# A change to a kernel

A Trainium2 kernel in raw Bass. Each change is traced through the code before it is run; then its result is given, and at the end why.

## The inputs

From the reference program:

~~~python
kernel_name = 'mk_macaron_d1_jaxref_r8_39bb2c'
~~~

The reference program's inputs, by name, type and shape:

~~~text
L0_attn_x: float32 [4, 1024, 128]
L0_attn_norm_scale: float32 [128]
L0_attn_conv_w: float32 [128, 1, 4]
L0_attn_conv_b: float32 [128]
L0_attn_in_proj_w: float32 [128, 384]
L0_attn_dt_bias: float32 [128]
L0_attn_head_mix: float32 [16, 16]
L0_attn_out_proj_w: float32 [128, 128]
L0_ffn_gate_w: float32 [128, 8]
L0_ffn_w1: float32 [8, 128, 512]
L0_ffn_b1: float32 [8, 512]
L0_ffn_w2: float32 [8, 512, 128]
L0_ffn_b2: float32 [8, 128]
~~~

## The kernel

This version passes the check below. Parts that the changes do not touch are left out, as marked.

~~~python
from contextlib import ExitStack
import concourse.bass as bass
from concourse import mybir
ALU = mybir.AluOpType
ACT = mybir.ActivationFunctionType
F32 = mybir.dt.float32
F32R = mybir.dt.float32r
U32 = mybir.dt.uint32
AX_X = mybir.AxisListType.X
P = 128
HALF = 512
CHUNK = 32
LN_EPS, RMS_EPS = 1e-5, 1e-6
XN_MAX = 60000.0
# ... lines 15 to 21 stand in the diff
    "dve": {"stats": 0, "normalise": 9, "widen": 10, "split_z": 22, "route": 15, "coef": 26,
            "split_w1": 24, "bias": 31, "scale_w2": 31},
    "pool": {"rstd": 2},
# ... lines 25 to 33 stand in the diff
    "pool": {"rms": 30, "affine": 31},
    "sp": {"store": 8},
}
def macaron_kernel(nc, x, wpack, gate_w, proj, vecs, rope, out):
    B, N, D = x.shape
    E = gate_w.shape[1]
    F = (wpack.shape[2] - 1) // (2 + 1 / P)
    F = int(round(F))
    FT = F // P
    NT = N // P
# ... lines 44 to 46 left out
    PASSES = 2 * B
# ... lines 48 to 52 left out
    assert D == P and N == 2 * HALF and PACK == 2 * F + FT + 1
    H = vecs.shape[1] - 4 - 3
    DH = D // H
    with ExitStack() as ctx:
        def sb(name, shape, dt=F32):
            return ctx.enter_context(nc.sbuf_tensor(name, shape, dt))
        def sem(name):
            return ctx.enter_context(nc.semaphore(name))
        hid_ps = ctx.enter_context(nc.psum_tensor("hid_ps", [P, 2, N], F32))
        y_ps = ctx.enter_context(nc.psum_tensor("y_ps", [P, N], F32))
        aux_ps = ctx.enter_context(nc.psum_tensor("aux_ps", [P, N], F32))
        xt = sb("xt", [P, B, NT, D])
        ident = sb("ident", [P, P])
# ... lines 66 to 72 stand in the diff
        rope_sb = sb("rope_sb", [P, 2, N])
        head_eye = sb("head_eye", [P, DH])
        mix_sb = sb("mix_sb", [P, H, DH])
        in_chunk = sb("in_chunk", [P, N])
        cum_cap = sb("cum_cap", [P, NCH])
        w_sb = sb("w_sb", [P, 2, TOP, PACK])
        f_stat = sb("f_stat", [P, NT, 6])
# ... lines 80 to 82 left out
        f_tok = sb("f_tok", [P, NT, D])
# ... lines 84 to 101 left out
        m_var = sb("m_var", [P, 2, NT])
        m_inv = sb("m_inv", [P, 2, NT])
        m_gain = sb("m_gain", [P, NT])
        m_shift = sb("m_shift", [P, NT])
        m_tok = sb("m_tok", [P, NT, D])
        PAD = 3
        xs = sb("xs", [P, PAD + N])
# ... lines 109 to 115 stand in the diff
        alpha = sb("alpha", [P, N])
        small = sb("small", [P, 2, NCH])
        small_e = sb("small_e", [P, 2, NCH])
        cumd = sb("cumd", [P, NCH])
        ncd = sb("ncd", [P, NCH])
        carry = sb("carry", [P, NCH])
        carry_p = sb("carry_p", [P, NCH])
        va = sb("va", [P, N])
        vb = sb("vb", [P, N])
        u = sb("u", [P, N])
        state = sb("state", [P, N])
        gated = sb("gated", [P, N])
# ... lines 128 to 131 left out
        x_in = [sem(f"x_in{b}") for b in range(B)]
        x_in_tail = sem("x_in_tail")
        proj_in, rope_in, small_in, vecs_in = sem("proj_in"), sem("rope_in"), sem("small_in"), sem("vecs_in")
        w1_head_in, w1_head_hi, w1_head_lo = sem("w1_head_in"), sem("w1_head_hi"), sem("w1_head_lo")
        w1_in = [[sem(f"w1_in{i}_{k}") for k in range(TOP)] for i in range(2)]
        w2_in = [sem(f"w2_in{i}") for i in range(2)]
        out_done = sem("out_done")
        made_ident, made_const, made_proj, made_mix = (
            sem("made_ident"), sem("made_const"), sem("made_proj"), sem("made_mix"))
        f_stats_step, f_aggr_done = sem("f_stats_step"), sem("f_aggr_done")
        f_var_eps, f_rstd_done, f_norm_done = sem("f_var_eps"), sem("f_rstd_done"), sem("f_norm_done")
        f_rstd_head, zwide_up = sem("f_rstd_head"), sem("zwide_up")
        f_turned, zt_ready, zwide_ready = sem("f_turned"), sem("zt_ready"), sem("zwide_ready")
        logits_up, logits_read, top_ready = sem("logits_up"), sem("logits_read"), sem("top_ready")
        index_ready, diff_ready, tanh_ready, coef_ready = (
            sem("index_ready"), sem("diff_ready"), sem("tanh_ready"), sem("coef_ready"))
        zhi_ready, zlo_ready = sem("zhi_ready"), sem("zlo_ready")
        w1_hi_ready, w1_lo_ready = sem("w1_hi_ready"), sem("w1_lo_ready")
        w2_hi_ready, w2_lo_ready = sem("w2_hi_ready"), sem("w2_lo_ready")
        hid_hi_ready, hid_lo_ready = sem("hid_hi_ready"), sem("hid_lo_ready")
        bias2a_ready, bias2_ready, w2_scaled = sem("bias2a_ready"), sem("bias2_ready"), sem("w2_scaled")
        hid_up, hid_ready, hid_used = sem("hid_up"), sem("hid_ready"), sem("hid_used")
        yt_ready, y_turned, x_updated = sem("yt_ready"), sem("y_turned"), sem("x_updated")
        m_stats_step, m_aggr_done, m_pool_step = sem("m_stats_step"), sem("m_aggr_done"), sem("m_pool_step")
        m_affine_ready, m_norm_done, x_plus_h = sem("m_affine_ready"), sem("m_norm_done"), sem("x_plus_h")
        m_turned, xs_ready, xs_clipped, conv_step = (
            sem("m_turned"), sem("xs_ready"), sem("xs_clipped"), sem("conv_step"))
        silu_tanh, silu_done = sem("silu_tanh"), sem("silu_done")
        silu_hi_done, silu_lo_done, proj_hi_ready = sem("silu_hi_done"), sem("silu_lo_done"), sem("proj_hi_ready")
        dt_up, dt_exp, dt_ln, dt_done = sem("dt_up"), sem("dt_exp"), sem("dt_ln"), sem("dt_done")
        decay_sum, decay_done, dstep_done, first_done = (
# ... lines 163 to 170 stand in the diff
            sem("gate_up"), sem("gate_tanh"), sem("heads_up"), sem("gated_done"), sem("out_up"), sem("x_mixed"))
# ... lines 172 to 178 stand in the diff
            return sum(by_parts(s) for s in range(slot + 1))
# ... lines 180 to 189 stand in the diff
            if offset_by_parts is None:
                offset_by_parts = offset
            return [s for s in range(PASSES * SLOTS)
                    if tick == TICKS * s + (offset_by_parts if by_parts(s) else offset)]
        def split_at(tick, offset):
            return [s for s in slot_at(tick, offset) if by_parts(s)]
        block = ctx.enter_context(nc.Block())
        @block.sync
        def _(sp):
            def load_x(b):
                sp.dma_start(xt[:, b, :, :], x[b].rearrange("(t p) d -> p t d", p=P)).then_inc(x_in[b], 16)
            def load_experts(q):
# ... lines 202 to 206 left out
                for k in range(TOP):
                    e = sp.value_load(top_i[0:1, k:k + 1], min_val=0, max_val=E - 1)
                    src.append(wpack[bass.ds(e, 1), :, :].rearrange("e p n -> p (e n)"))
# ... lines 210 to 222 left out
            for tick in range(LAST):
                for q in after_pass(tick, AFTER["sp"]["store"]):
                    if q >= B:
                        for i, tiles in enumerate(parts_of(q, NT)):
                            sp.wait_ge(x_updated, 2 * q + (2 if q < PASSES - 1 else 1 + i))
                            sp.dma_start(out[q - B].rearrange("(t p) d -> p t d", p=P)[:, tiles, :],
                                         xt[:, q - B, tiles, :]).then_inc(out_done, 16)
                for q in before_pass(tick, BEFORE["sp"]["load"]):
                    load_experts(q)
            sp.wait_ge(out_done, 16 * (B + 1))
        @block.gpsimd
        def _(pool):
            nc.gpsimd.memset(ident[:, :], 0.0).then_inc(made_ident, 1)
            pool.wait_ge(made_ident, 1)
            nc.gpsimd.affine_select(out=ident[:, :], in_=ident[:, :], compare_op=ALU.not_equal, fill=1.0,
# ... lines 238 to 244 left out
            pool.dma_start(proj_sb[:, :, :], proj.rearrange("p (k n) -> p k n", n=P)).then_inc(proj_in, 16)
            pool.dma_start(rope_sb[:, :, :], rope.rearrange("k p n -> p k n")).then_inc(rope_in, 16)
            def rstd_of(q, tiles, step, done):
                nc.gpsimd.tensor_scalar(f_ve[:, tiles], f_mv[:, tiles, 1], LN_EPS, None, ALU.add).then_inc(f_var_eps, 1)
                pool.wait_ge(f_var_eps, step)
                nc.gpsimd.tensor_tensor(f_rstd[:, tiles], f_ve[:, tiles], neg_half[:, 0, tiles],
                                        ALU.pow).then_inc(done, 1)
            def pass_rstd(q):
                if q == 0:
                    pool.wait_ge(f_aggr_done, NT // 2)
                    rstd_of(q, slice(0, NT // 2), 1, f_rstd_head)
                    pool.wait_ge(f_aggr_done, NT)
                    rstd_of(q, slice(NT // 2, NT), 2, f_rstd_done)
                else:
                    pool.wait_ge(f_aggr_done, NT * (q + 1))
                    pool.wait_ge(f_norm_done, NT * q)
                    rstd_of(q, slice(0, NT), q + 2, f_rstd_done)
            def mixer_rms(b):
                pool.wait_ge(m_aggr_done, NT * (b + 1))
                nc.gpsimd.tensor_scalar(m_var[:, 0, :], m_mv[:, :, 1], LN_EPS, None, ALU.add).then_inc(m_pool_step, 1)
                nc.gpsimd.tensor_scalar(m_var[:, 1, :], m_mv[:, :, 1], 1.0 + RMS_EPS, LN_EPS * RMS_EPS,
                                        ALU.mult, ALU.add).then_inc(m_pool_step, 1)
# ... lines 267 to 271 left out
            def mixer_affine(b):
# ... lines 273 to 276 left out
                nc.gpsimd.tensor_tensor(m_shift[:, :], m_mv[:, :, 0], m_inv[:, 0, :],
                                        ALU.mult).then_inc(m_pool_step, 1)
                pool.wait_ge(m_pool_step, POOL_STEPS * b + 4)
                nc.gpsimd.tensor_scalar(m_shift[:, :], m_shift[:, :], -1.0, None,
                                        ALU.mult).then_inc(m_affine_ready, 1)
# ... lines 282 to 287 left out
            before, after = BEFORE["pool"], AFTER["pool"]
            for tick in range(LAST):
                for q in before_pass(tick, before["rstd"], 2):
                    pass_rstd(q)
                for b in mixer_at(tick, after["rms"]):
                    mixer_rms(b)
                for b in mixer_at(tick, after["affine"]):
                    mixer_affine(b)
        @block.scalar
        def _(act):
            def turn_z(q):
# ... lines 299 to 302 left out
                nc.scalar.activation(f_feat, aux_ps[:, :], ACT.Copy, accum_out=zsum[:, :]).then_inc(zt_ready, 1)
                act.wait_ge(zt_ready, q + 1)
                if q >= 2:
                    act.wait_ge(hid_up, SLOTS * (q - 1))
                nc.scalar.activation(z_hi[:, q % 2, :], f_feat, ACT.Copy).then_inc(zhi_ready, 1)
            def read_logits(q):
# ... lines 309 to 311 left out
                logits = aux_ps[:, 0:E] if q else y_ps[:, HALF:HALF + E]
                nc.scalar.activation(logit[:, :], logits, ACT.Copy).then_inc(logits_read, 1)
# ... lines 314 to 316 left out
            def split_w1(q):
                if q >= 2:
                    act.wait_ge(hid_up, SLOTS * (q - 1))
                for k in range(TOP):
                    head = P if q == 0 and k == 0 else 0
                    if head:
                        act.wait_ge(w1_head_in, 16)
                        nc.scalar.activation(w1_hi[:, 0, 0, 0:head], w_sb[:, 0, 0, 0:head],
                                             ACT.Copy).then_inc(w1_head_hi, 1)
                    act.wait_ge(w1_in[q % 2][k], 16 * (q // 2 + 1))
                    nc.scalar.activation(w1_hi[:, q % 2, k, head:], w_sb[:, q % 2, k, head:F],
                                         ACT.Copy).then_inc(w1_hi_ready, 1)
            def gelu(slot):
                q, t = divmod(slot, SLOTS)
# ... lines 331 to 333 left out
                k, f = divmod(t, FT)
# ... lines 335 to 337 left out
            def split_hid(slot):
# ... lines 339 to 341 left out
                nc.scalar.activation(hid_hi[:, slot % 2, :], hid[:, slot % HBUF, :],
                                     ACT.Copy).then_inc(hid_hi_ready, 1)
            def split_w2(q):
# ... lines 345 to 349 left out
                for k in range(TOP if n else 0):
                    nc.scalar.activation(w2_hi[:, q % 2, k, 0:n], w_sb[:, q % 2, k, W2_AT:W2_AT + n], ACT.Copy,
                                         scale=coef[:, q % 2, k:k + 1]).then_inc(w2_hi_ready, 1)
            def pass_out(q):
# ... lines 354 to 356 left out
                for i, cols in enumerate(parts_of(q, N)):
                    act.wait_ge(hid_used, SLOTS * (q + 1) + i)
                    nc.scalar.activation(yt[:, cols], y_ps[:, cols], ACT.Identity,
                                         bias=bias2[:, q % 2, :]).then_inc(yt_ready, 1)
            def mixer_scale(b):
# ... lines 362 to 364 left out
                nc.scalar.activation(xs[:, PAD:], aux_ps[:, :], ACT.Copy, scale=norm_scale).then_inc(xs_ready, 1)
# ... lines 366 to 382 left out
            def mixer_silu_hi(b):
                act.wait_ge(silu_done, b + 1)
                if b:
                    act.wait_ge(gate_up, b)
                nc.scalar.activation(silu_hi[:, :], silu[:, :], ACT.Copy).then_inc(silu_hi_done, 1)
            def mixer_dt(b):
                nc.scalar.preload_act_table_set("natural_log_exp_and_others")
                act.wait_ge(dt_up, b + 1)
                if b:
                    act.wait_ge(u_ready, b)
                nc.scalar.activation(dt_t[:, :], aux_ps[:, :], ACT.Exp, bias=dt_bias).then_inc(dt_exp, 1)
# ... lines 394 to 399 stand in the diff
                if b:
                    act.wait_ge(final_done, b)
                nc.scalar.activation(alpha[:, :], dstep[:, :], ACT.Exp).then_inc(alpha_exp, 1)
                act.wait_ge(first_done, b + 1)
                act.wait_ge(small_done, b + 1)
                nc.scalar.activation(small_e[:, :, :], small[:, :, :], ACT.Exp).then_inc(small_exp, 1)
                nc.scalar.preload_act_table_set("gelu_and_others")
            def mixer_gate(b):
                act.wait_ge(gate_up, b + 1)
                if b:
                    act.wait_ge(out_up, 2 * b)
                nc.scalar.activation(gated[:, :], aux_ps[:, :], ACT.Tanh, scale=0.5).then_inc(gate_tanh, 1)
# ... lines 412 to 420 left out
            act.wait_ge(made_const, 6)
            before, after = BEFORE["act"], AFTER["act"]
            for tick in range(LAST):
                for slot in slot_at(tick, 0):
                    gelu(slot)
                if tick == 1:
# ... lines 427 to 433 stand in the diff
                    mixer_silu(b)
                for q in after_pass(tick, after["out"]):
                    pass_out(q)
                for q in before_pass(tick, before["turn"]):
                    turn_z(q)
                for q in before_pass(tick, before["logits"]):
                    read_logits(q)
                for q in before_pass(tick, before["tanh"]):
                    top_tanh(q)
                for q in before_pass(tick, before["split_w1"]):
                    split_w1(q)
                for q in before_pass(tick, before["split_w2"]):
                    split_w2(q)
                for b in mixer_at(tick, after["scale"]):
                    mixer_scale(b)
                for b in mixer_at(tick, after["residual"]):
                    mixer_residual(b)
                for b in mixer_at(tick, after["tap"]):
                    mixer_tap(b)
                for b in mixer_at(tick, after["silu_hi"]):
# ... lines 454 to 459 stand in the diff
                    mixer_gate(b)
        @block.tensor
        def _(pe):
            def up(slot):
                q, t = divmod(slot, SLOTS)
                k, f = divmod(t, FT)
# ... lines 466 to 473 left out
                rows = slice(f * P, (f + 1) * P)
                hi, lo = w1_hi[:, q % 2, k, rows], w1_lo[:, q % 2, k, rows]
                for w, z, first, end in ((hi, z_hi, True, False), (hi, z_lo, False, False), (lo, z_hi, False, True)):
                    if t == 0 and z is z_lo:
                        pe.wait_ge(zlo_ready, q + 1)
                    if slot == 0 and w is lo:
                        pe.wait_ge(w1_head_lo, 1)
                    elif (slot == 1 or f == 0) and w is lo:
                        pe.wait_ge(w1_lo_ready, TOP * q + k + 1)
                    for h in range(2):
                        cols = slice(h * HALF, (h + 1) * HALF)
                        last = nc.tensor.matmul(hid_ps[:, slot % 2, cols], w, z[:, q % 2, cols],
                                                start=first, stop=end)
                last.then_inc(hid_up, 1)
            def down(slot):
                q, t = divmod(slot, SLOTS)
                k, f = divmod(t, FT)
# ... lines 491 to 496 left out
                if by_parts(slot):
                    rows = slice(f * P, (f + 1) * P)
                    hi, lo = w2_hi[:, q % 2, k, rows], w2_lo[:, q % 2, k, rows]
                    h_hi, h_lo = hid_hi[:, slot % 2, :], hid_lo[:, slot % 2, :]
                    terms = [(hi, h_hi, hid_hi_ready), (lo, h_hi, None), (hi, h_lo, hid_lo_ready)]
# ... lines 502 to 505 left out
                for i, (wt, src, ready) in enumerate(terms):
                    if ready:
                        pe.wait_ge(ready, split_slots(slot))
                    for half in range(2):
                        cols = slice(half * HALF, (half + 1) * HALF)
                        end = i == len(terms) - 1
                        last = nc.tensor.matmul(y_ps[:, cols], wt, src[:, cols], start=t == 0 and i == 0,
                                                stop=t == SLOTS - 1 and end)
                        if slot == PASSES * SLOTS - 1 and end and half == 0:
                            last.then_inc(hid_used, 1)
                last.then_inc(hid_used, 1)
            last_reader = []
            def take_aux(*reader):
                before = last_reader.pop() if last_reader else None
                last_reader.append(reader)
                def free(half):
                    if before and (half == 0 or before[2] > before[1]):
                        pe.wait_ge(before[0], before[1 + half])
                return free
            def turn(tiles, free, tile_ready, before):
                for t in range(NT):
                    if t % (NT // 2) == 0:
                        free(t // (NT // 2))
                    pe.wait_ge(tile_ready, before + t + 1)
                    last = nc.tensor.transpose(aux_ps[:, t * P:(t + 1) * P], tiles(t), ident[:, :])
                return last
            def pre_norm(q):
                free = take_aux(zt_ready, q + 1, q + 1)
                turn(lambda t: f_tok[:, t, :], free, f_norm_done, NT * q).then_inc(f_turned, 1)
            def pre_route(q):
                pe.wait_ge(zwide_ready, q + 1)
                free = take_aux(logits_read, q + 1, q + 1)
                free(0)
                free(1)
                nc.tensor.matmul(aux_ps[:, 0:E], zsum_wide[:, :], gate_sb[:, :],
                                 start=True, stop=True).then_inc(logits_up, 1)
            def post(q):
                free = take_aux(x_updated, 2 * q + 1, 2 * q + 2)
                pe.wait_ge(yt_ready, q + 1)
                for half in range(2):
                    free(half)
                    if q == PASSES - 1:
                        pe.wait_ge(yt_ready, q + 1 + half)
                    for t in range(half * NT // 2, (half + 1) * NT // 2):
                        cols = slice(t * P, (t + 1) * P)
                        last = nc.tensor.transpose(aux_ps[:, cols], yt[:, cols], ident[:, :])
                    last.then_inc(y_turned, 1)
            def mixer_norm(b):
                free = take_aux(xs_ready, b + 1, b + 1)
                turn(lambda t: m_tok[:, t, :], free, m_norm_done, NT * b).then_inc(m_turned, 1)
            def project_silu(b, w, free, done, by_half):
                if w == 0:
                    pe.wait_ge(silu_hi_done, b + 1)
                    if b == 0:
                        pe.wait_ge(made_proj, 3)
                for half in range(2):
                    free(half)
                    cols = slice(half * HALF, (half + 1) * HALF)
                    for wt, z, first, end in ((proj_hi, silu_hi, True, False), (proj_lo, silu_hi, False, False),
                                              (proj_hi, silu_lo, False, True)):
                        if w == 0 and half == 0 and z is silu_lo:
                            pe.wait_ge(silu_lo_done, b + 1)
                        last = nc.tensor.matmul(aux_ps[:, cols], wt[:, w, :], z[:, cols], start=first, stop=end)
                    if by_half or half == 1:
                        last.then_inc(done, 1)
            def mixer_dt(b):
# ... lines 572 to 581 stand in the diff
                    pe.wait_ge(made_mix, 1)
                free = take_aux(gated_done, 2 * b + 1, 2 * b + 2)
                for half in range(2):
                    free(half)
                    cols = slice(half * HALF, (half + 1) * HALF)
                    nc.tensor.matmul(aux_ps[:, cols], mix_sb[:, :, :].rearrange("p m d -> p (m d)"),
                                     state[:, cols], start=True, stop=True).then_inc(heads_up, 1)
            def mixer_out(b):
                free = take_aux(x_mixed, 2 * b + 1, 2 * b + 2)
                for half in range(2):
                    free(half)
# ... lines 593 to 599 stand in the diff
            for t in range(NT):
                pe.wait_ge(f_norm_done, t + 1)
                last = nc.tensor.matmul(y_ps[:, 0:P], f_tok[:, t, :], ones[:, :], start=t == 0, stop=t == NT - 1)
            last.then_inc(zwide_up, 1)
            pe.wait_ge(small_in, 16)
            pe.wait_ge(zwide_ready, 1)
            nc.tensor.matmul(y_ps[:, HALF:HALF + E], zsum_wide[:, :], gate_sb[:, :],
# ... lines 607 to 611 left out
            before, after = BEFORE["pe"], AFTER["pe"]
            for tick in range(LAST):
                for slot in slot_at(tick, 0):
                    up(slot)
                for slot in slot_at(tick, SLOT["down"], SLOT["down_parts"]):
                    down(slot)
                for q in after_pass(tick, after["turn_y"]):
                    post(q)
                for q in before_pass(tick, before["norm"]):
                    pre_norm(q)
                for q in before_pass(tick, before["route"]):
                    pre_route(q)
                for b in mixer_at(tick, after["norm"]):
                    mixer_norm(b)
                for b in mixer_at(tick, after["dt"]):
# ... lines 627 to 634 stand in the diff
                    mixer_heads(b)
                for b in mixer_at(tick, after["out"]):
                    mixer_out(b)
        @block.vector
        def _(dve):
            V = nc.vector
            def pass_stats(q):
                b = q % B
                if q < B:
                    dve.wait_ge(x_in[b], 16)
                else:
                    dve.wait_ge(x_mixed, 2 * (b + 1))
# ... lines 647 to 656 left out
            def pass_normalise(q):
# ... lines 658 to 661 left out
                for t in range(NT):
# ... lines 663 to 666 left out
                    V.tensor_scalar(f_tok[:, t, :], xt[:, q % B, t, :], f_mv[:, t, 0:1], f_rstd[:, t:t + 1],
                                    ALU.subtract, ALU.mult).then_inc(f_norm_done, 1)
# ... lines 669 to 687 left out
            def widen_sum(q):
                dve.wait_ge(zt_ready, q + 1)
                if q:
                    dve.wait_ge(logits_up, q)
                V.tensor_scalar(zsum_wide[:, :], ones[:, :], zsum[:, 0:1], None, ALU.mult).then_inc(zwide_ready, 1)
            def route(q):
                dve.wait_ge(logits_read, q + 1)
# ... lines 695 to 702 left out
            def coefficients(q):
                dve.wait_ge(tanh_ready, q + 1)
                for k in range(TOP):
                    V.tensor_scalar(coef[:, q % 2, k:k + 1], top_t[:, :], 0.25 if k == 0 else -0.25, 0.25,
                                    ALU.mult, ALU.add).then_inc(coef_ready, 1)
            def scale_w2(q):
# ... lines 709 to 711 left out
                for k in range(TOP):
                    if n:
                        dve.wait_ge(w2_hi_ready, TOP * sum(split_of(p) > 0 for p in range(q)) + k + 1)
                        V.scalar_tensor_tensor(w2_lo[:, q % 2, k, 0:n], w_sb[:, q % 2, k, W2_AT:W2_AT + n],
                                               coef[:, q % 2, k:k + 1], w2_hi[:, q % 2, k, 0:n].bitcast(F32),
                                               ALU.mult, ALU.subtract).then_inc(w2_lo_ready, 1)
                    if n < F:
                        w2 = w_sb[:, q % 2, k, W2_AT + n:W2_AT + F]
                        V.tensor_scalar(w2, w2, coef[:, q % 2, k:k + 1], None, ALU.mult).then_inc(w2_scaled, 1)
# ... lines 721 to 726 left out
            def out_bias(q):
# ... lines 728 to 730 left out
                V.tensor_scalar(bias2a[:, :], b2[0], coef[:, q % 2, 0:1], None, ALU.mult).then_inc(bias2a_ready, 1)
                dve.wait_ge(bias2a_ready, q + 1)
                V.scalar_tensor_tensor(bias2[:, q % 2, :], b2[1], coef[:, q % 2, 1:2], bias2a[:, :],
                                       ALU.mult, ALU.add).then_inc(bias2_ready, 1)
            def update_x(q):
                xb = xt[:, q % B, :, :].rearrange("p t d -> p (t d)")
                for half in range(2):
                    cols = slice(half * HALF, (half + 1) * HALF)
                    dve.wait_ge(y_turned, 2 * q + 1 + half)
                    V.tensor_tensor(xb[:, cols], aux_ps[:, cols], xb[:, cols], ALU.add).then_inc(x_updated, 1)
            def mixer_stats(b):
                dve.wait_ge(x_updated, 2 * (b + 1))
# ... lines 743 to 749 left out
            def mixer_normalise(b):
# ... lines 751 to 754 left out
                for t in range(NT):
                    V.tensor_scalar(m_tok[:, t, :], xt[:, b, t, :], m_mv[:, t, 0:1], m_inv[:, 1, t:t + 1],
                                    ALU.subtract, ALU.mult).then_inc(m_norm_done, 1)
            def mixer_clip(b):
                dve.wait_ge(xs_ready, b + 1)
                V.tensor_scalar(xs[:, PAD:], xs[:, PAD:], XN_MAX, -XN_MAX, ALU.min, ALU.max).then_inc(xs_clipped, 1)
            def mixer_conv(b, k):
                dve.wait_ge(conv_step, 4 * b + k)
                V.scalar_tensor_tensor(xc[:, :], xs[:, k:k + N], conv_w[:, k:k + 1], xc[:, :],
                                       ALU.mult, ALU.add).then_inc(conv_step, 1)
            def mixer_silu(b):
                dve.wait_ge(silu_tanh, b + 1)
                V.scalar_tensor_tensor(silu[:, :], silu[:, :], 1.0, xc[:, :],
                                       ALU.add, ALU.mult).then_inc(silu_done, 1)
            def mixer_silu_lo(b):
                dve.wait_ge(silu_hi_done, b + 1)
                if b:
                    dve.wait_ge(gate_up, b)
                V.tensor_tensor(silu_lo[:, :], silu[:, :], silu_hi[:, :].bitcast(F32),
                                ALU.subtract).then_inc(silu_lo_done, 1)
            def mixer_decay(b):
# ... lines 776 to 778 left out
                V.tensor_tensor_scan(decay[:, :], in_chunk[:, :], dt_t[:, :], 0.0,
                                     ALU.mult, ALU.add).then_inc(decay_sum, 1)
# ... lines 781 to 787 left out
            def mixer_carry_decay(b):
# ... lines 789 to 791 left out
                V.tensor_scalar(small[:, 0, :], first_of(decay), -1.0, None, ALU.mult).then_inc(first_done, 1)
                V.tensor_tensor_scan(cumd[:, :], last_of(decay), cum_cap[:, :], 0.0,
                                     ALU.add, ALU.min).then_inc(cumd_done, 1)
                dve.wait_ge(cumd_done, b + 1)
                V.tensor_scalar(ncd[:, :], cumd[:, :], cumd[:, 0:1], DECAY_MAX,
                                ALU.subtract, ALU.min).then_inc(ncd_done, 1)
                dve.wait_ge(ncd_done, b + 1)
# ... lines 799 to 805 stand in the diff
                dve.wait_ge(v_rot, b + 1)
                V.tensor_tensor(u[:, :], va[:, :], dt_t[:, :], ALU.mult).then_inc(u_ready, 1)
# ... lines 808 to 822 stand in the diff
                dve.wait_ge(alpha_done, b + 1)
                dve.wait_ge(u_ready, b + 1)
                if b:
                    dve.wait_ge(heads_up, 2 * b)
                V.tensor_tensor_scan(state[:, :], alpha[:, :], u[:, :], 0.0, ALU.mult, ALU.add).then_inc(local_done, 1)
            def mixer_scan2(b):
                dve.wait_ge(local_done, b + 1)
                dve.wait_ge(small_exp, b + 1)
                V.tensor_tensor_scan(carry[:, 1:NCH], last_of(state)[:, 0:NCH - 1], small_e[:, 1, 1:NCH], 0.0,
                                     ALU.add, ALU.mult).then_inc(carry_done, 1)
                dve.wait_ge(carry_done, b + 1)
                V.tensor_tensor(carry_p[:, 1:NCH], carry[:, 1:NCH], small_e[:, 0, 1:NCH],
                                ALU.mult).then_inc(carry_scaled, 1)
# ... lines 836 to 839 left out
                V.tensor_tensor_scan(state[:, :], alpha[:, :], u[:, :], 0.0, ALU.mult, ALU.add).then_inc(final_done, 1)
            def mixer_gated(b):
                dve.wait_ge(gate_tanh, b + 1)
                for half in range(2):
                    cols = slice(half * HALF, (half + 1) * HALF)
                    dve.wait_ge(heads_up, 2 * b + 1 + half)
                    V.scalar_tensor_tensor(gated[:, cols], gated[:, cols], 1.0, aux_ps[:, cols],
                                           ALU.add, ALU.mult).then_inc(gated_done, 1)
            def mixer_add(b):
                dve.wait_ge(x_plus_h, NT * (b + 1))
                xb = xt[:, b, :, :].rearrange("p t d -> p (t d)")
                for half in range(2):
                    cols = slice(half * HALF, (half + 1) * HALF)
                    dve.wait_ge(out_up, 2 * b + 1 + half)
                    V.tensor_tensor(xb[:, cols], aux_ps[:, cols], xb[:, cols], ALU.add).then_inc(x_mixed, 1)
# ... lines 855 to 867 stand in the diff
            dve.wait_ge(zwide_up, 1)
            V.tensor_copy(zsum_wide[:, :], y_ps[:, 0:P]).then_inc(zwide_ready, 1)
            route(0)
            pass_stats(1)
            split_z(0)
            coefficients(0)
            dve.wait_ge(proj_in, 16)
            flat = proj_sb[:, :, :].rearrange("p k n -> p (k n)")
            V.tensor_scalar(flat, flat, 0.5, None, ALU.mult).then_inc(made_proj, 1)
# ... lines 877 to 881 left out
            before, after = BEFORE["dve"], AFTER["dve"]
            for tick in range(LAST):
                for slot in split_at(tick, SLOT["lo"]):
# ... lines 885 to 888 left out
                for q in before_pass(tick, before["stats"], 2):
                    pass_stats(q)
                for q in before_pass(tick, before["normalise"], 2):
                    pass_normalise(q)
                for q in after_pass(tick, after["update"]):
                    update_x(q)
                for b in mixer_at(tick, after["stats"]):
                    mixer_stats(b)
                for q in before_pass(tick, before["widen"]):
                    widen_sum(q)
                for q in before_pass(tick, before["split_z"]):
                    split_z(q)
                for q in before_pass(tick, before["route"]):
                    route(q)
                for q in before_pass(tick, before["coef"]):
                    coefficients(q)
                for q in before_pass(tick, before["split_w1"]):
                    split_w1(q)
                for q in before_pass(tick, before["scale_w2"]):
                    scale_w2(q)
                for q in before_pass(tick, before["bias"]):
                    out_bias(q)
                for b in mixer_at(tick, after["normalise"]):
                    mixer_normalise(b)
                for b in mixer_at(tick, after["clip"]):
                    mixer_clip(b)
                for k in range(1, 4):
                    for b in mixer_at(tick, after[f"conv{k}"]):
                        mixer_conv(b, k)
                for b in mixer_at(tick, after["silu"]):
                    mixer_silu(b)
                for b in mixer_at(tick, after["silu_lo"]):
                    mixer_silu_lo(b)
                for b in mixer_at(tick, after["cos"]):
                    mixer_cos(b)
                for b in mixer_at(tick, after["sin"]):
                    mixer_sin(b)
                for b in mixer_at(tick, after["decay"]):
                    mixer_decay(b)
                for b in mixer_at(tick, after["dstep"]):
                    mixer_dstep(b)
                for b in mixer_at(tick, after["carry"]):
                    mixer_carry_decay(b)
                for b in mixer_at(tick, after["u"]):
                    mixer_input(b)
                for b in mixer_at(tick, after["u2"]):
                    mixer_times_dt(b)
                for b in mixer_at(tick, after["scan"]):
                    mixer_scan(b)
                for b in mixer_at(tick, after["scan2"]):
                    mixer_scan2(b)
                for b in mixer_at(tick, after["gated"]):
                    mixer_gated(b)
                for b in mixer_at(tick, after["add"]):
                    mixer_add(b)
def kernel(L0_attn_x, L0_attn_norm_scale, L0_attn_conv_w, L0_attn_conv_b, L0_attn_in_proj_w, L0_attn_dt_bias,
           L0_attn_head_mix, L0_attn_out_proj_w, L0_ffn_gate_w, L0_ffn_w1, L0_ffn_b1, L0_ffn_w2, L0_ffn_b2):
    import numpy as np
    import concourse.bacc as bacc
    from concourse.bass_utils import run_bass_kernel_spmd
    def arr(a):
        return np.ascontiguousarray(np.asarray(a))
    x = arr(L0_attn_x)
    B, N, D = x.shape
    H = L0_attn_head_mix.shape[0]
    dh = D // H
    E, _, F = L0_ffn_w1.shape
    ft = F // D
    w2 = arr(L0_ffn_w2).reshape(E, ft, D, D).transpose(0, 2, 1, 3).reshape(E, D, F)
# ... lines 958 to 974 stand in the diff
    nc = bacc.Bacc("TRN2", target_bir_lowering=False, num_devices=1)
    aps = []
    for name in list(ins):
        a = ins[name] = np.ascontiguousarray(ins[name])
        aps.append(nc.dram_tensor(name, a.shape, mb.dt.from_np(a.dtype), kind="ExternalInput").ap())
    res = nc.dram_tensor("out_dram", x.shape, mb.dt.float32, kind="ExternalOutput").ap()
# ... lines 981 to 983 left out
~~~

## The check

Each version is built for the chip and then run in the instruction-level simulator with its race detector on. The run must end, and the outputs must be finite and agree with the reference within bounds. A version can fail by a data race, a semaphore race, a deadlock, NaN or inf, wrong values, a read of memory that it has not written, or a refusal by the build. The simulator fills memory that was never written with NaN and refuses most reads of bytes that still belong to an earlier tile. The race detector takes semaphore waits and drains, with what follows from them, as order. Queue order serves between TensorE's matmuls and transposes, except in the row-tile case below; on another engine it does not order a compute instruction's write after an earlier compute instruction's read, whatever the distance. It also counts as data races, when nothing orders them, two engines on one PSUM bank and 32-partition quadrant, reads included; two matmuls from different row tiles of one tiling mode into one bank and quadrant; and two Pool instructions in which different Q7 cores both read or both write the same 16 partitions, the cores being counted from each operand's start partition. A wait on an engine's compute instruction covers its earlier compute instructions. Most reads of SBUF or PSUM bytes last written under another tensor's name are refused, padding included.

## Change 1, to the kernel above

~~~diff
--- before.py
+++ after.py
@@ -15,7 +15,10 @@
 DT_MIN, DT_MAX = 0.001, 2.0
 DECAY_MAX, CUM_DECAY_MAX = 20.0, 80.0
 TICKS = 4
-SLOT = {"down": 7, "down_parts": 9, "hi": 1, "lo": 6, "parts": 0, "parts_alone": 3, "parts_first": 2}
+SLOT = {"down": 7, "down_parts": 9, "hi": 1, "lo": 6}
+PARTS = {0: 2, 1: 0, 2: 0, 3: 0, 4: 0, 5: 3, 6: 3, 7: 3}
+HOLD = {0: 0, 1: 0, 2: 0, 3: 0}
+LATE = {2: 0, 3: 0, 4: 0, 5: 0, 6: 0, 7: 0}
 BEFORE = {
     "pe": {"norm": 10, "route": 14},
     "act": {"turn": 8, "tanh": 24, "split_w1": 20, "split_w2": 28, "logits": 9},
@@ -25,9 +28,9 @@
     "sp": {"load": 15},
 }
 AFTER = {
-    "pe": {"turn_y": 4, "norm": 16, "dt": 31, "v": 32, "vs": 35, "gate": 51, "heads": 59, "out": 60},
+    "pe": {"turn_y": 4, "norm": 16, "dt": 31, "v": 32, "gate": 51, "heads": 59, "out": 60},
     "act": {"out": 2, "scale": 16, "silu": 21, "dt": 30, "decay": 37, "gate": 51, "silu_hi": 25, "residual": 20,
-            "tap": 16},
+            "tap": 16, "swap": 33},
     "dve": {"update": 8, "stats": 10, "normalise": 13, "silu": 25, "cos": 32, "sin": 37, "decay": 32,
             "carry": 37, "u": 42, "scan": 46, "gated": 57, "add": 62, "silu_lo": 27, "clip": 19,
             "conv1": 22, "conv2": 22, "conv3": 22, "dstep": 37, "u2": 42, "scan2": 53},
@@ -66,7 +69,7 @@
         ones = sb("ones", [P, P])
         neg_half = sb("neg_half", [P, 2, NT])
         gate_sb = sb("gate_sb", [P, E])
-        proj_sb = sb("proj_sb", [P, 5, P])
+        proj_sb = sb("proj_sb", [P, 4, P])
         vec_sb = sb("vec_sb", [P, 7 + H])
         conv_w, conv_b = vec_sb[:, 0:4], vec_sb[:, 4:5]
         dt_bias, norm_scale, mix_col = vec_sb[:, 5:6], vec_sb[:, 6:7], vec_sb[:, 7:7 + H]
@@ -109,7 +112,7 @@
         xc = sb("xc", [P, N])
         silu = sb("silu", [P, N])
         silu_hi, silu_lo = sb("silu_hi", [P, N], F32R), sb("silu_lo", [P, N], F32R)
-        proj_hi, proj_lo = sb("proj_hi", [P, 4, P], F32R), sb("proj_lo", [P, 4, P], F32R)
+        proj_hi, proj_lo = sb("proj_hi", [P, 3, P], F32R), sb("proj_lo", [P, 3, P], F32R)
         dt_t = sb("dt_t", [P, N])
         decay = sb("decay", [P, N])
         dstep = sb("dstep", [P, N])
@@ -163,8 +166,8 @@
             sem("decay_sum"), sem("decay_done"), sem("dstep_done"), sem("first_done"))
         cumd_done, ncd_done, small_done = sem("cumd_done"), sem("ncd_done"), sem("small_done")
         alpha_exp, small_exp, alpha_done = sem("alpha_exp"), sem("small_exp"), sem("alpha_done")
-        v_up, v_cos, vs_up, v_sin, v_rot, u_ready = (
-            sem("v_up"), sem("v_cos"), sem("vs_up"), sem("v_sin"), sem("v_rot"), sem("u_ready"))
+        v_up, v_cos, v_swapped, v_sin, v_rot, u_ready = (
+            sem("v_up"), sem("v_cos"), sem("v_swapped"), sem("v_sin"), sem("v_rot"), sem("u_ready"))
         local_done, carry_done, carry_scaled, u_seeded, final_done = (
             sem("local_done"), sem("carry_done"), sem("carry_scaled"), sem("u_seeded"), sem("final_done"))
         gate_up, gate_tanh, heads_up, gated_done, out_up, x_mixed = (
@@ -172,7 +175,7 @@
         PERIOD = TICKS * SLOTS
         LAST = PASSES * PERIOD + max(AFTER[e][k] for e, k in (("pe", "turn_y"), ("dve", "update"), ("sp", "store"))) + 1
         def split_of(q):
-            return SLOT["parts_first"] if q == 0 else SLOT["parts_alone"] if q > B else SLOT["parts"]
+            return PARTS[q]
         def by_parts(slot):
             return slot % FT < split_of(slot // SLOTS)
         def split_slots(slot):
@@ -180,10 +183,9 @@
         def after_pass(tick, offset):
             return [q for q in range(PASSES) if tick == PERIOD * (q + 1) + offset]
         def mixer_at(tick, offset):
-            return [b for b in after_pass(tick, offset) if b < B]
+            return [b for b in range(B) if tick == PERIOD * (b + 1) + offset + HOLD[b]]
         def before_pass(tick, offset, first=1):
-            q, r = divmod(tick - offset, PERIOD)
-            return [q + 1] if r == 0 and first <= q + 1 < PASSES else []
+            return [q for q in range(first, PASSES) if tick == PERIOD * (q - 1) + offset + LATE.get(q, 0)]
         def parts_of(q, n):
             return [slice(0, n)] if q < PASSES - 1 else [slice(0, n // 2), slice(n // 2, n)]
         def slot_at(tick, offset, offset_by_parts=None):
@@ -394,6 +396,12 @@
                 act.wait_ge(dt_exp, b + 1)
                 nc.scalar.activation(dt_t[:, :], dt_t[:, :], ACT.Ln, bias=1.0).then_inc(dt_ln, 1)
                 nc.scalar.preload_act_table_set("gelu_and_others")
+            def mixer_swap(b):
+                act.wait_ge(v_up, 2 * (b + 1))
+                if b:
+                    act.wait_ge(v_rot, b)
+                for to, of in ((slice(0, P // 2), slice(P // 2, P)), (slice(P // 2, P), slice(0, P // 2))):
+                    nc.scalar.activation(vb[to, :], aux_ps[of, :], ACT.Copy).then_inc(v_swapped, 1)
             def mixer_decay(b):
                 nc.scalar.preload_act_table_set("natural_log_exp_and_others")
                 act.wait_ge(dstep_done, b + 1)
@@ -427,7 +435,7 @@
                     split_w2(0)
                 if tick == 3 * TICKS:
                     act.wait_ge(made_proj, 1)
-                    nc.scalar.activation(proj_hi[:, :, :], proj_sb[:, 0:4, :], ACT.Copy).then_inc(proj_hi_ready, 1)
+                    nc.scalar.activation(proj_hi[:, :, :], proj_sb[:, 0:3, :], ACT.Copy).then_inc(proj_hi_ready, 1)
                 for slot in split_at(tick, SLOT["hi"]):
                     split_hid(slot)
                 for b in mixer_at(tick, after["silu"]):
@@ -454,6 +462,8 @@
                     mixer_silu_hi(b)
                 for b in mixer_at(tick, after["dt"]):
                     mixer_dt(b)
+                for b in mixer_at(tick, after["swap"]):
+                    mixer_swap(b)
                 for b in mixer_at(tick, after["decay"]):
                     mixer_decay(b)
                 for b in mixer_at(tick, after["gate"]):
@@ -572,10 +582,8 @@
                 project_silu(b, 0, take_aux(dt_exp, b + 1, b + 1), dt_up, False)
             def mixer_v(b):
                 project_silu(b, 1, take_aux(v_cos, 2 * b + 1, 2 * b + 2), v_up, True)
-            def mixer_vs(b):
-                project_silu(b, 2, take_aux(v_sin, 2 * b + 1, 2 * b + 2), vs_up, True)
             def mixer_gate(b):
-                project_silu(b, 3, take_aux(gate_tanh, b + 1, b + 1), gate_up, False)
+                project_silu(b, 2, take_aux(gate_tanh, b + 1, b + 1), gate_up, False)
             def mixer_heads(b):
                 pe.wait_ge(final_done, b + 1)
                 if b == 0:
@@ -593,7 +601,7 @@
                     pe.wait_ge(gated_done, 2 * b + 1 + half)
                     for t in range(half * NT // 2, (half + 1) * NT // 2):
                         cols = slice(t * P, (t + 1) * P)
-                        last = nc.tensor.matmul(aux_ps[:, cols], gated[:, cols], proj_sb[:, 4, :],
+                        last = nc.tensor.matmul(aux_ps[:, cols], gated[:, cols], proj_sb[:, 3, :],
                                                 start=True, stop=True)
                     last.then_inc(out_up, 1)
             pe.wait_ge(made_const, 2)
@@ -627,8 +635,6 @@
                     mixer_dt(b)
                 for b in mixer_at(tick, after["v"]):
                     mixer_v(b)
-                for b in mixer_at(tick, after["vs"]):
-                    mixer_vs(b)
                 for b in mixer_at(tick, after["gate"]):
                     mixer_gate(b)
                 for b in mixer_at(tick, after["heads"]):
@@ -799,7 +805,7 @@
                 V.tensor_tensor(small[:, 1, 1:NCH], ncd[:, 0:NCH - 1], ncd[:, 1:NCH],
                                 ALU.subtract).then_inc(small_done, 1)
             def mixer_input(b):
-                dve.wait_ge(v_sin, 2 * (b + 1))
+                dve.wait_ge(v_sin, b + 1)
                 V.tensor_tensor(va[:, :], va[:, :], vb[:, :], ALU.add).then_inc(v_rot, 1)
             def mixer_times_dt(b):
                 dve.wait_ge(dt_done, b + 1)
@@ -808,15 +814,12 @@
             def mixer_cos(b):
                 for half in range(2):
                     cols = slice(half * HALF, (half + 1) * HALF)
-                    dve.wait_ge(v_up, 2 * b + 1 + half)
+                    dve.wait_ge(v_swapped, 2 * (b + 1))
                     V.tensor_tensor(va[:, cols], aux_ps[:, cols], rope_sb[:, 0, cols],
                                     ALU.mult).then_inc(v_cos, 1)
             def mixer_sin(b):
-                for half in range(2):
-                    cols = slice(half * HALF, (half + 1) * HALF)
-                    dve.wait_ge(vs_up, 2 * b + 1 + half)
-                    V.tensor_tensor(vb[:, cols], aux_ps[:, cols], rope_sb[:, 1, cols],
-                                    ALU.mult).then_inc(v_sin, 1)
+                dve.wait_ge(v_swapped, 2 * (b + 1))
+                V.tensor_tensor(vb[:, :], vb[:, :], rope_sb[:, 1, :], ALU.mult).then_inc(v_sin, 1)
             def mixer_scan(b):
                 dve.wait_ge(alpha_exp, b + 1)
                 V.memset(first_of(alpha), 0.0).then_inc(alpha_done, 1)
@@ -855,13 +858,14 @@
             def mixer_constants():
                 dve.wait_ge(made_ident, 2)
                 dve.wait_ge(vecs_in, 16)
-                V.tensor_reduce(head_eye[:, :], ident[:, :].rearrange("p (h d) -> p d h", d=DH), AX_X,
+                V.tensor_reduce(head_eye[:, :].rearrange("p (a j) -> p a j", a=2),
+                                ident[:, :].rearrange("p (a h j) -> p a j h", a=2, h=H), AX_X,
                                 ALU.add).then_inc(made_proj, 1)
                 dve.wait_ge(made_proj, 2)
                 V.tensor_tensor(mix_sb[:, :, :], head_eye[:, :].unsqueeze(1).broadcast_to([P, H, DH]),
                                 mix_col.unsqueeze(2).broadcast_to([P, H, DH]), ALU.mult).then_inc(made_mix, 1)
                 dve.wait_ge(proj_hi_ready, 1)
-                V.tensor_tensor(proj_lo[:, :, :], proj_sb[:, 0:4, :], proj_hi[:, :, :].bitcast(F32),
+                V.tensor_tensor(proj_lo[:, :, :], proj_sb[:, 0:3, :], proj_hi[:, :, :].bitcast(F32),
                                 ALU.subtract).then_inc(made_proj, 1)
             pass_stats(0)
             pass_normalise(0)
@@ -958,17 +962,18 @@
     b1 = arr(L0_ffn_b1).reshape(E, ft, D).transpose(0, 2, 1)
     b2 = arr(L0_ffn_b2)[:, :, None]
     wpack = np.concatenate([arr(L0_ffn_w1), b1, w2, b2], axis=2)
+    halves = np.arange(D).reshape(H, 2, dh // 2).transpose(1, 0, 2).reshape(D)
     win = arr(L0_attn_in_proj_w)
-    swapped = win[:, D:2 * D].reshape(D, H, 2, dh // 2)[:, :, ::-1, :].reshape(D, D)
-    proj = np.concatenate([win[:, :2 * D], swapped, win[:, 2 * D:], arr(L0_attn_out_proj_w)], axis=1)
+    proj = np.concatenate([win[:, :D][:, halves], win[:, D:2 * D][:, halves], win[:, 2 * D:],
+                           arr(L0_attn_out_proj_w)], axis=1)
     vecs = np.concatenate([arr(L0_attn_conv_w).reshape(D, -1), arr(L0_attn_conv_b)[:, None],
-                           arr(L0_attn_dt_bias)[:, None], arr(L0_attn_norm_scale)[:, None],
-                           np.repeat(arr(L0_attn_head_mix), dh, axis=0)], axis=1)
+                           arr(L0_attn_dt_bias)[halves][:, None], arr(L0_attn_norm_scale)[:, None],
+                           np.repeat(arr(L0_attn_head_mix), dh, axis=0)[halves]], axis=1)
     inv = (1.0 / np.float32(10000.0) ** (np.arange(0, dh, 2, dtype=np.float32) / np.float32(dh))).astype(np.float32)
     ang = (np.arange(N, dtype=np.float32)[None, :] * inv[:, None]).astype(np.float32).astype(np.float64)
     cos, sin = np.cos(ang), np.sin(ang)
-    rope = np.stack([np.tile(np.concatenate([cos, cos]), (H, 1)),
-                     np.tile(np.concatenate([-sin, sin]), (H, 1))]).astype(np.float32)
+    rope = np.stack([np.tile(np.concatenate([cos, cos]), (H, 1))[halves],
+                     np.tile(np.concatenate([-sin, sin]), (H, 1))[halves]]).astype(np.float32)
     ins = {"x_dram": x, "wpack_dram": wpack, "gate_w_dram": arr(L0_ffn_gate_w), "proj_dram": proj,
            "vecs_dram": vecs, "rope_dram": rope}
     from concourse import mybir as mb
~~~

### Trace

1. The diff, in order.
- SLOT loses its parts keys; new PARTS, HOLD, LATE.
- AFTER: pe "vs" removed, act "swap": 33 added.
- proj_sb [P,5,P] to [P,4,P]; proj_hi/lo 4 to 3 slices.
- vs_up becomes v_swapped.
- split_of, mixer_at, before_pass rewritten.
- New ACT mixer_swap: aux_ps (PSUM, 1024 fp32, two banks) to vb with partition halves exchanged.
- proj_hi copy over 0:3; swap scheduled after ACT mixer_dt.
- PE mixer_vs removed; gate uses slice 2, out uses proj_sb[:, 3, :].
- mixer_input waits v_sin b+1; mixer_cos waits v_swapped; mixer_sin is one in-place op on vb.
- head_eye reduce re-indexed; proj_lo over 0:3.
- Host: `halves` permutation of the dt and v columns, dt_bias, head_mix rows, rope.

2. Schedule helpers. PARTS has 8 keys and HOLD 4, which fits B=4, PASSES=8. Old split_of: q=0 gives 2, q=1..4 give 0, q>4 gives 3; PARTS matches. HOLD and LATE are zero. Old before_pass gives q'+1 at tick = PERIOD·q'+offset; the new one gives q at PERIOD·(q−1)+offset, the same ticks. mixer_at likewise.

3. Is there a wait cycle from the moved cos wait? PE mixer_dt at 31 waits for the previous aux reader. ACT mixer_dt (30) waits dt_up. PE mixer_v (32): `free` waits dt_exp ≥ b+1, raises v_up to 2b+1, 2b+2. ACT swap (33) waits v_up ≥ 2(b+1). DVE cos at 32 now needs ACT to have passed tick 33. So ACT work from 30 to 33 must not need DVE work placed after cos at tick 32.
- Printed ACT entries in that window: gelu of slots at ticks 32 (tick = 4s), mixer_dt, swap. BEFORE act offsets are 8, 9, 20, 24, 28. "decay" is 37, "gate" 51.
- The value of SLOTS (PERIOD = 4·SLOTS) is left out, so entries wrapping modulo PERIOD cannot be placed exactly; offsets up to 31 in BEFORE suggest PERIOD ≥ 32.
- If PERIOD=32: after+32 is tick 0 of a period. DVE there runs pass_stats (offset 0) before cos; ACT "out": 2 of the next pass comes at +34, after swap. gelu at +32 needs up(slot) on PE at +32, whose first slot needs zlo_ready, w1_lo_ready from DVE split_z (22) and split_w1 (24) of the earlier period, already issued. bias and scale_w2 (31) also precede cos.
- split_hid at offset 1: for b=3, tick 5·PERIOD+1 is slot 0 of pass 5 with parts 3, run on ACT before swap in the same tick. Its waits are left out. DVE's lo split is at offset 6 and is for slots by parts; pass 4 has none, so split_slots before it belong to pass 0, long finished.
No cycle appears in the printed lines.

4. PE waits. The next aux user after mixer_v formerly was mixer_vs, waiting v_cos. Now whoever takes aux next pops the reader (v_cos, 2b+1, 2b+2) and waits on it per half. That is post(q) at turn_y (+36 if PERIOD=32), or pre_norm/gate. v_cos needs swap at ACT 33, which needs only PE tick 32. Between PE 32 and that wait nothing is demanded out of order.

5. aux_ps readers. Swap reads both banks on all quadrants; cos reads the same. ACT against PE write: v_up ≥ 2(b+1) covers both halves (b=0: 2; b=3: 8). ACT against DVE: `dve.wait_ge(v_swapped, 2 * (b + 1))` precedes both cos halves, and swap increments twice per b, so both copies are complete. The Trainium skill, page PSUM — Partial Sum Buffer, counts read against read as a collision; this wait separates them. Next PE write against the ACT read: PE waits v_cos, whose instruction started after v_swapped; order follows transitively. The removed mixer_vs carried waits on v_cos (kept through take_aux) and handed v_sin on as reader; sin no longer touches PSUM.

6. vb. Swap writes vb[0:64] and vb[64:128], disjoint, together whole, before any read. Sin reads and writes vb after v_swapped ≥ 2(b+1). mixer_input reads vb after v_sin ≥ b+1; sin increments once per b: 1, 2, 3, 4. Swap for b≥1 waits v_rot ≥ b, covering mixer_input(b−1) and, as a wait on a DVE instruction, sin(b−1). v_rot(b−1) comes at offset 42 of the earlier mixer, before swap(b) at PERIOD+33.

7. va. Cos writes va; mixer_input's v_sin wait covers the earlier DVE cos. Cos(b) overwrites va read by mixer_times_dt(b−1), which follows v_rot. ACT `mixer_dt` waits `u_ready >= b` at 30, before swap at 33, and cos waits v_swapped, so the order holds. rope_sb arrival: the wait on rope_in is in lines left out; the diff removes none.

8. Semaphore races. v_swapped increments for b+1 follow v_rot ≥ b+1, which follows both cos and sin waits of b. v_up for b+1: formerly waited by DVE, now by ACT at even values only; later increments follow v_cos through take_aux, which follows swap's wait. v_sin(b+1) is on the DVE queue after mixer_input(b)'s wait. All increments of each come from one engine.

9. Legality of swap. Input starts at partition 64, output at 0, 64 partitions each, and the reverse; both starts are quadrant boundaries, fp32 throughout, PSUM free size 1024 as in turn_z. Whether ScalarE accepts differing start partitions for input and output, the Trainium skill does not say; the refusal it lists concerns two SBUF inputs of VectorE ops. This stays open. Copy is in every table set, by the Trainium skill, page ScalarE: Activation LUTs.

10. Values. New position p = a·64 + h·(dh/2) + j holds old h·dh + a·dh/2 + j (H·dh/2 = 64). Exchanging partition halves flips a, the old `swapped`. rope rows are permuted equally: a=0 rows carry −sin, a=1 rows +sin. dt columns and dt_bias are permuted; the scans are per partition, so state is in the new order.
- head_eye: ident free index (a h j), viewed "p a j h", summed over h: head_eye[p, a'·dh/2+j'] = 1 when a', j' match p. Sizes 2·H·j = 128 give j = dh/2; output [P,2,dh/2].
- mix_sb[p,m,d] = head_eye[p,d]·mix_col[p,m], mix_col row p = head_mix[h(p)] by `[halves]`. The matmul output (m d) is in the original order, matching the unpermuted gate columns and out_proj.
- proj: win has 3 blocks plus out_proj, 4 slices: dt 0, v 1, gate 2, out 3. The 0.5 scaling covers all of `flat`. made_proj still counts three increments.

11. Weighing. No race, count mismatch or numeric error shows in the printed lines. Open points: a build refusal of the partition-shifting copy, then a wait cycle through omitted lines. The riskiest new access is ACT's read of aux_ps beside DVE's, closed by `dve.wait_ge(v_swapped, 2 * (b + 1))`. The forecast is a pass.

Verdict before the run: it passes the check (chance of passing: 77 in 100).

### Result

The version passed the check.

## Why change 1 passed

A near version failed with a data race:

~~~text
PsumBankConflict: PSUM bank conflict (core 0): Activation READ(aux_ps) and the earlier DVE READ(aux_ps) both use PSUM bank 6, partitions 64-95, and nothing orders them: the earlier instruction is DVE instruction #171 and engine Activation is only synchronized with DVE instructions through #150.
Prior Instruction I-2771 : DVE TensorTensor wait:S[v_up]>=1 out=[dt.float32@va_set:[[1024, 128], [1, 512]]] in=[dt.float32@aux_ps_set:[[1024, 128], [1, 512]], dt.float32@rope_sb_set:[[2048, 128], [1, 512]]] op=AluOpType.mult  update:S[v_cos]++1
[cut]
~~~

From that version to this one (the hunks that bear on the fault; 6 others are left out):

~~~diff
--- before.py
+++ after.py
@@ -816,5 +815,5 @@
                 for half in range(2):
                     cols = slice(half * HALF, (half + 1) * HALF)
-                    dve.wait_ge(v_up, 2 * b + 1 + half)
+                    dve.wait_ge(v_swapped, 2 * (b + 1))
                     V.tensor_tensor(va[:, cols], aux_ps[:, cols], rope_sb[:, 0, cols],
                                     ALU.mult).then_inc(v_cos, 1)
~~~

The new `mixer_swap` makes ScalarE a second reader of `aux_ps` after `mixer_v`, beside VectorE's `mixer_cos`. The deciding rule is the check's: two engines on one PSUM bank and 32-partition quadrant must be ordered, reads included. The Trainium skill, page PSUM — Partial Sum Buffer, agrees: an overlapping ScalarE read and VectorE read raise a collision error, and colliding readers mostly get wrong data.

`dve.wait_ge(v_swapped, 2 * (b + 1))` in `mixer_cos` keeps this right. Swap increments `v_swapped` twice per b, so both copies finish before either cos half starts. TensorE's next write waits on `v_cos`, which follows those copies.

The near version had `dve.wait_ge(v_up, 2 * b + 1 + half)` there, so cos waited on TensorE alone, and by the message Activation was ordered only after DVE instructions through #150, not after #171. Its message shows the DVE side: I-2771 waits `v_up>=1`, reads 512 columns of `aux_ps`, writes `va` and updates `v_cos`, which is cos for b=0, half 0. The Activation read is cut from the message. It is likely the first swap copy, whose source `slice(P // 2, P)` includes partitions 64-95.

The build and simulator accepted the partition-shifting copy; on the chip it is not run.

The trace in hindsight. Step 5 decided it: it named ScalarE's read beside VectorE's and closed it with `dve.wait_ge(v_swapped, 2 * (b + 1))`, the line whose absence failed the near version. No step's conclusion is found false, but step 4's "needs only PE tick 32" leaves out swap's `act.wait_ge(v_rot, b)` for b ≥ 1, which step 6 supplies.

Steps resting on left-out lines or guesses: step 3 assumed PERIOD=32 and lacked the waits of `gelu`, `up` and `split_hid`; step 4's next taker of `aux_ps` used the same assumption; step 7 left the `rope_in` wait unseen; step 10 took the reference's layout from the old host code.

The pass settles, for build and simulator only, step 9's doubt on differing start partitions, the wait cycle, and the permuted values.

To carry over. When a change adds a second engine reading a PSUM tile that another engine already reads, check that one reader is ordered after the other for every shared bank and quadrant, for instance by a wait on the other's completion count; both waiting on the producing matmul does not order them.
